# First full version of the two-direction graph-attention kernel: five hand-synchronised engine streams, pipelined over eight groups of four batches

A Trainium2 kernel in raw Bass, reviewed for correctness before it was run.

## The reference

~~~python
import numpy as np
import jax
import jax.numpy as jnp
def _softmax(x, axis=-1):
    return jax.nn.softmax(x, axis=axis)
def _gelu(x):
    return jax.nn.gelu(x, approximate=True)
def _silu(x):
    return jax.nn.silu(x)
def _sigmoid(x):
    return jax.nn.sigmoid(x)
def _layernorm(x, axis=-1, eps=1e-05):
    m = jnp.mean(x, axis=axis, keepdims=True)
    v = jnp.var(x, axis=axis, keepdims=True)
    return (x - m) / jnp.sqrt(v + eps)
def _scatter_add(tgt, idx, src, axis=0):
    return tgt.at[idx].add(src)
def _segment_sum(src, seg, n):
    return jax.ops.segment_sum(src, seg, n)
kernel_name = 'mk_cond_seq_d1_seqx_r2_a1fec1'
def setup_inputs(seed: int=0):
    np.random.seed(seed)
    _w = jnp.asarray
    def _rec_inputs():
        import jax
        import jax.numpy as jnp
        _rk = jax.random.key(seed)
        x = 1.648e-05 + 1 * jax.random.normal(jax.random.fold_in(_rk, 1), (32, 128, 512), jnp.float32)
        _lenS = 128 - jax.random.randint(jax.random.fold_in(_rk, 7), (32,), 0, max(1, 128 // 4) + 1, jnp.int32)
        _lenS2 = 128 - jax.random.randint(jax.random.fold_in(_rk, 8), (32,), 0, max(1, 128 // 4) + 1, jnp.int32)
        cond_1024 = 0.00191187 + 0.999416 * jax.random.normal(jax.random.fold_in(_rk, 11), (32, 512), jnp.float32)
        _validS = jnp.arange(128)[None, :] < _lenS[:, None]
        _validS2 = jnp.arange(128)[None, :] < _lenS2[:, None]
        _causal = jnp.tril(jnp.ones((128, 128), dtype=bool))
        mask_BxSxSx11_ik0 = jnp.where(jnp.ones((32, 128, 128, 11), dtype=bool), 0, 1).astype(jnp.int32)
        return (x, cond_1024, mask_BxSxSx11_ik0)
    x, cond_1024, mask_BxSxSx11_ik0 = _rec_inputs()
    def _L0_cond_setup():
        import jax, jax.numpy as jnp
        import numpy as np
        NONGT = 20
        H = 16
        NEG = -9000000000000000.0
        def _gat_attention(self_feat, cond_adj, label_bias, Wq, bq, Wk, bk, Wout, bout):
            B, N, F = self_feat.shape
            ng = min(NONGT, N)
            dh = F // H
            kv = self_feat[:, :ng]
            qh = (self_feat @ Wq.T + bq).reshape(B, N, H, dh)
            kh = (kv @ Wk.T + bk).reshape(B, ng, H, dh)
            aff = jnp.einsum('bnhd,bmhd->bnhm', qh, kh) * (1.0 / np.sqrt(dh))
            mask = cond_adj[:, :, None, :] > 0
            aff = jnp.where(mask, aff, NEG) + label_bias[:, :, None, :]
            w = jax.nn.softmax(aff, axis=-1)
            out_t = jnp.einsum('bnhm,bmf->bnhf', w, kv)
            out = jnp.einsum('bnhf,hgf->bnhg', out_t, Wout) + bout.reshape(H, F // H)
            return out.reshape(B, N, F)
        def _forward(v, q, adj, W_self, b_self, w_bias, b_bias, Wq, bq, Wk, bk, Wout, bout):
            adj_f = adj.astype(jnp.float32)
            exp_v = v
            row_zero = exp_v.sum(-1) == 0
            q_exp = jnp.where(row_zero[..., None], 0.0, q[:, None, :])
            vcq = jnp.concatenate([exp_v, q_exp], axis=-1)
            self_feat = vcq @ W_self.T + b_self
            output = self_feat
            for d in range(2):
                A = adj_f if d == 0 else jnp.swapaxes(adj_f, 1, 2)
                A = A[:, :, :NONGT, :]
                cond = A.sum(-1)
                vb = A @ w_bias + b_bias
                output = output + _gat_attention(self_feat, cond, vb, Wq[d], bq[d], Wk[d], bk[d], Wout[d], bout[d])
            rel = jax.nn.relu(output)
            return exp_v + rel
        key = jax.random.key(seed)
        ks = jax.random.split(key, 8)
        B, N, L, F, Q = (128, 36, 11, 512, 512)
        IN = F + Q
        s = 0.02
        return {'v': jax.random.normal(ks[0], (B, N, F), jnp.float32), 'q': jax.random.normal(ks[1], (B, Q), jnp.float32), 'adj': jax.random.randint(ks[2], (B, N, N, L), 0, 2, jnp.int32), 'W_self': jax.random.normal(ks[3], (F, IN), jnp.float32) * s, 'b_self': jnp.zeros((F,), jnp.float32), 'w_bias': jax.random.normal(ks[4], (L,), jnp.float32) * s, 'b_bias': jnp.zeros((), jnp.float32), 'Wq': jax.random.normal(ks[5], (2, F, F), jnp.float32) * s, 'bq': jnp.zeros((2, F), jnp.float32), 'Wk': jax.random.normal(ks[6], (2, F, F), jnp.float32) * s, 'bk': jnp.zeros((2, F), jnp.float32), 'Wout': jax.random.normal(ks[7], (2, H, F // H, F), jnp.float32) * s, 'bout': jnp.zeros((2, F), jnp.float32)}
    _L0_cond_all = _L0_cond_setup()
    _L0_cond_in = {k: v for k, v in _L0_cond_all.items() if k in ('W_self', 'b_self', 'w_bias', 'b_bias', 'Wq', 'bq', 'Wk', 'bk', 'Wout', 'bout')}
    del _L0_cond_all
    return {'x': x, 'cond_1024': cond_1024, 'mask_BxSxSx11_ik0': mask_BxSxSx11_ik0, 'L0_cond_W_self': _L0_cond_in['W_self'], 'L0_cond_b_self': _L0_cond_in['b_self'], 'L0_cond_w_bias': _L0_cond_in['w_bias'], 'L0_cond_b_bias': _L0_cond_in['b_bias'], 'L0_cond_Wq': _L0_cond_in['Wq'], 'L0_cond_bq': _L0_cond_in['bq'], 'L0_cond_Wk': _L0_cond_in['Wk'], 'L0_cond_bk': _L0_cond_in['bk'], 'L0_cond_Wout': _L0_cond_in['Wout'], 'L0_cond_bout': _L0_cond_in['bout']}
def reference(x, cond_1024, mask_BxSxSx11_ik0, L0_cond_W_self, L0_cond_b_self, L0_cond_w_bias, L0_cond_b_bias, L0_cond_Wq, L0_cond_bq, L0_cond_Wk, L0_cond_bk, L0_cond_Wout, L0_cond_bout):
    import jax
    import jax.numpy as jnp
    def _L0_cond_ref(v, q, adj, W_self, b_self, w_bias, b_bias, Wq, bq, Wk, bk, Wout, bout):
        import jax, jax.numpy as jnp
        import numpy as np
        NONGT = 20
        H = 16
        NEG = -9000000000000000.0
        def _gat_attention(self_feat, cond_adj, label_bias, Wq, bq, Wk, bk, Wout, bout):
            B, N, F = self_feat.shape
            ng = min(NONGT, N)
            dh = F // H
            kv = self_feat[:, :ng]
            qh = (self_feat @ Wq.T + bq).reshape(B, N, H, dh)
            kh = (kv @ Wk.T + bk).reshape(B, ng, H, dh)
            aff = jnp.einsum('bnhd,bmhd->bnhm', qh, kh) * (1.0 / np.sqrt(dh))
            mask = cond_adj[:, :, None, :] > 0
            aff = jnp.where(mask, aff, NEG) + label_bias[:, :, None, :]
            w = jax.nn.softmax(aff, axis=-1)
            out_t = jnp.einsum('bnhm,bmf->bnhf', w, kv)
            out = jnp.einsum('bnhf,hgf->bnhg', out_t, Wout) + bout.reshape(H, F // H)
            return out.reshape(B, N, F)
        def _forward(v, q, adj, W_self, b_self, w_bias, b_bias, Wq, bq, Wk, bk, Wout, bout):
            adj_f = adj.astype(jnp.float32)
            exp_v = v
            row_zero = exp_v.sum(-1) == 0
            q_exp = jnp.where(row_zero[..., None], 0.0, q[:, None, :])
            vcq = jnp.concatenate([exp_v, q_exp], axis=-1)
            self_feat = vcq @ W_self.T + b_self
            output = self_feat
            for d in range(2):
                A = adj_f if d == 0 else jnp.swapaxes(adj_f, 1, 2)
                A = A[:, :, :NONGT, :]
                cond = A.sum(-1)
                vb = A @ w_bias + b_bias
                output = output + _gat_attention(self_feat, cond, vb, Wq[d], bq[d], Wk[d], bk[d], Wout[d], bout[d])
            rel = jax.nn.relu(output)
            return exp_v + rel
        return _forward(v, q, adj, W_self, b_self, w_bias, b_bias, Wq, bq, Wk, bk, Wout, bout)
    x = _L0_cond_ref(x, cond_1024, mask_BxSxSx11_ik0, L0_cond_W_self, L0_cond_b_self, L0_cond_w_bias, L0_cond_b_bias, L0_cond_Wq, L0_cond_bq, L0_cond_Wk, L0_cond_bk, L0_cond_Wout, L0_cond_bout)
    return x
_drawn_inputs = setup_inputs
def setup_inputs(seed=0):
    import zlib
    import numpy as np
    out = dict(_drawn_inputs(seed))
    spreads = {'L0_cond_b_self': (0.0, 0.1),
     'L0_cond_bq': (0.0, 0.1),
     'L0_cond_bk': (0.0, 0.1),
     'L0_cond_bout': (0.0, 0.1)}
    factors = {}
    for name, (base, spread) in spreads.items():
        noise = np.random.default_rng([zlib.crc32(name.encode()), seed]).standard_normal(out[name].shape)
        drawn = base * np.exp(spread * noise) if base else spread * noise
        out[name] = jnp.asarray(drawn.astype(out[name].dtype))
    for name, factor in factors.items():
        out[name] = (out[name] * factor).astype(out[name].dtype)
    return out
~~~

## The kernel

A first version; none has passed the check yet.

The kernel computes the self features, both directions of masked 16-head attention over the first 20 nodes, and the final relu plus residual, for 32 batches in 8 groups of 4. Large products run as three float32r passes on high and low parts. While the attention of group g runs, the projections of group g+1 are computed and the input of group g+2 is fetched and split into high and low parts. All ordering is by explicit semaphores, with three rotating PSUM banks for the projections and small SBUF rings for raw input, scores and weights.

~~~python
from contextlib import ExitStack
import numpy as np
import concourse.bass as bass
from concourse import mybir
F32 = mybir.dt.float32
F32R = mybir.dt.float32r
I32 = mybir.dt.int32
ALU = mybir.AluOpType
ACT = mybir.ActivationFunctionType
AX_X = mybir.AxisListType.X
P = 128
NEG = -9000000000000000.0
def cond_gat_kernel(nc, xT, x, condT, adj, WvT, WqqT, b_self, w_bias, b_bias, WqT, bq, WkT, bk,
                    WoT, bout, out):
    GROUPS, FC, _, TOK = xT.shape
    B, N, F = x.shape
    D = WqT.shape[0]
    GB = B // GROUPS
    L = w_bias.shape[1]
    M = adj.shape[2] // (GB * D * L)
    MP = 32
    DH = 32
    H = F // DH
    HC = P // DH
    HP = H // 2
    HM = H * M
    SCALE = float(1.0 / np.sqrt(DH))
    assert N == P and F == FC * P and TOK == GB * N and GB == HC and D * 2 * MP == P
    BIG = 3
    U_NZ = 0
    U_SF = 1
    U_K = U_SF + FC
    U_Q = U_K + D
    U_V = U_Q + D * FC
    UNITS = U_V + D
    USES = [len(range(k, UNITS, BIG)) for k in range(BIG)]
    T_RING, W_RING, X_RING, RAW_RING = 3, 2, GB, 2
    with ExitStack() as ctx:
        def sb(name, shape, dt=F32):
            return ctx.enter_context(nc.sbuf_tensor(name, shape, dt))
        def sem(name):
            return ctx.enter_context(nc.semaphore(name))
        wv_hi, wv_lo = sb("wv_hi", [P, FC, F], F32R), sb("wv_lo", [P, FC, F], F32R)
        wq_hi = [sb(f"wq_hi{d}", [P, FC, F], F32R) for d in range(D)]
        wq_lo = [sb(f"wq_lo{d}", [P, FC, F], F32R) for d in range(D)]
        wk = sb("wk", [P, D, FC, F])
        wo = sb("wo", [P, D, FC, F])
        cond_hilo = sb("cond_hilo", [P, F], F32R)
        bself_c = sb("bself_c", [P, FC])
        bq_c = sb("bq_c", [P, D, FC])
        bk_c = sb("bk_c", [P, D, FC])
        bout_r = sb("bout_r", [P, D, F])
        wb_r = sb("wb_r", [P, L])
        bb_r = sb("bb_r", [P, 1])
        ident = sb("ident", [P, P])
        ident_r = sb("ident_r", [P, P], F32R)
        ones_r = sb("ones_r", [P, P], F32R)
        batch_of = sb("batch_of", [P, B])
        x_raw = sb("x_raw", [P, RAW_RING, TOK])
        x_hi, x_lo = sb("x_hi", [P, FC, TOK], F32R), sb("x_lo", [P, FC, TOK], F32R)
        x_tok = sb("x_tok", [P, X_RING, F])
        nz_rows = sb("nz_rows", [P, TOK], F32R)
        sf_hi = [sb(f"sf_hi{p}", [P, FC, TOK], F32R) for p in range(2)]
        sf_lo = [sb(f"sf_lo{p}", [P, FC, TOK], F32R) for p in range(2)]
        keys = sb("keys", [P, FC, GB, MP])
        qT = sb("qT", [P, D, FC, TOK])
        k_bd = sb("k_bd", [P, D, FC, GB, HC * M])
        v_bd = sb("v_bd", [P, GB, HP, 2 * DH])
        adj_sb = sb("adj_sb", [P, GB * D * M, L], I32)
        prod = sb("prod", [P, GB * D * M // 2, L])
        count = sb("count", [P, GB * D * M])
        label = sb("label", [P, GB * D * M])
        comb = sb("comb", [P, GB, D, M])
        t = [sb(f"t{k}", [P, D * H, M]) for k in range(T_RING)]
        t_max = [sb(f"t_max{k}", [P, D * H]) for k in range(T_RING)]
        t_sum = [sb(f"t_sum{k}", [P, D * H]) for k in range(T_RING)]
        t_inv = [sb(f"t_inv{k}", [P, D * H]) for k in range(T_RING)]
        w = [sb(f"w{k}", [P, HP, D, 2, MP]) for k in range(W_RING)]
        wT = [sb(f"wT{k}", [P, 2, 4, N]) for k in range(W_RING)]
        cond_sb = keys[:].rearrange("p c b m -> p c (b m)")
        stage = [qT[:, d, :, :] for d in range(2)]
        big = [ctx.enter_context(nc.psum_tensor(f"big{k}", [P, 512], F32)) for k in range(BIG)]
        aff = [ctx.enter_context(nc.psum_tensor(f"aff{d}", [P, 512], F32)) for d in range(D)]
        wt_ps = [ctx.enter_context(nc.psum_tensor(f"wt_ps{k}", [P, 512], F32)) for k in range(2)]
        out_ps = ctx.enter_context(nc.psum_tensor("out_ps", [P, 512], F32))
        stage_full = [sem(f"stage_full{k}") for k in range(2)]
        stage_used = [sem(f"stage_used{k}") for k in range(2)]
        small_full = sem("small_full")
        cond_full = sem("cond_full")
        wk_full, wo_full = sem("wk_full"), sem("wo_full")
        consts = sem("consts")
        zeroed = sem("zeroed")
        cond_ready = sem("cond_ready")
        cond_rounded = sem("cond_rounded")
        wv_ready, wq_ready = sem("wv_ready"), sem("wq_ready")
        w_rounded = sem("w_rounded")
        raw_full = [sem(f"raw_full{k}") for k in range(RAW_RING)]
        x_hi_done, x_lo_done = sem("x_hi_done"), sem("x_lo_done")
        nz_done = sem("nz_done")
        big_done = sem("big_done")
        bank_free = [sem(f"bank_free{k}") for k in range(BIG)]
        sf_hi_done, sf_done = sem("sf_hi_done"), sem("sf_done")
        keys_done = sem("keys_done")
        k_done, v_done, q_done = sem("k_done"), sem("v_done"), sem("q_done")
        adj_full = sem("adj_full")
        adj_step, adj_read, comb_done = sem("adj_step"), sem("adj_read"), sem("comb_done")
        aff_done = sem("aff_done")
        t_added, t_maxed, t_shifted, t_exped = sem("t_added"), sem("t_maxed"), sem("t_shifted"), sem("t_exped")
        t_summed, t_inverted = sem("t_summed"), sem("t_inverted")
        w_done = sem("w_done")
        wt_done, wt_copied = sem("wt_done"), sem("wt_copied")
        pv_done, result_done = sem("pv_done"), sem("result_done")
        xtok_full = [sem(f"xtok_full{k}") for k in range(X_RING)]
        stored = [sem(f"stored{k}") for k in range(X_RING)]
        SMALLS = 7
        def pipeline(eng, step):
            with eng.Fori(0, GROUPS // 2 - 1) as i:
                step(i * 2, 0, True)
                step(i * 2 + 1, 1, True)
            step(GROUPS - 2, 0, True)
            step(GROUPS - 1, 1, False)
        block = ctx.enter_context(nc.Block())
        @block.sync
        def _(sp):
            def load_raw(g, c):
                if not (isinstance(g, int) and g == 0 and c < RAW_RING):
                    sp.wait_ge(x_lo_done, g * FC + (c - RAW_RING + 1))
                src = xT[g, c] if isinstance(g, int) else xT[bass.ds(g, 1), c]
                sp.dma_start(x_raw[:, c % RAW_RING, :], src.rearrange("a p t -> (a p) t") if not isinstance(g, int) else src
                             ).then_inc(raw_full[c % RAW_RING], 16)
            def load_adj(g):
                if not (isinstance(g, int) and g == 0):
                    sp.wait_ge(adj_read, g)
                src = adj[g] if isinstance(g, int) else adj[bass.ds(g, 1)].rearrange("a p t -> (a p) t")
                sp.dma_start(adj_sb[:].rearrange("p a l -> p (a l)"), src).then_inc(adj_full, 16)
            sp.dma_start(cond_sb[:, :, 0:B], condT.rearrange("(c p) b -> p c b", p=P)).then_inc(cond_full, 16)
            sp.dma_start(cond_sb[:, :, B:2 * B], condT.rearrange("(c p) b -> p c b", p=P)).then_inc(cond_full, 16)
            sp.dma_start(stage[0], WqqT.rearrange("(c p) f -> p c f", p=P)).then_inc(stage_full[0], 16)
            load_raw(0, 0)
            load_raw(0, 1)
            sp.dma_start(stage[1], WvT.rearrange("(c p) f -> p c f", p=P)).then_inc(stage_full[1], 16)
            load_raw(0, 2)
            load_raw(0, 3)
            sp.dma_start(bself_c[:], b_self).then_inc(small_full, 16)
            sp.dma_start(bq_c[:], bq).then_inc(small_full, 16)
            sp.dma_start(bk_c[:], bk).then_inc(small_full, 16)
            sp.dma_start(bout_r[:, 0, :], bout[0:1, :].partition_broadcast(P)).then_inc(small_full, 16)
            sp.dma_start(bout_r[:, 1, :], bout[1:2, :].partition_broadcast(P)).then_inc(small_full, 16)
            sp.dma_start(wb_r[:], w_bias.partition_broadcast(P)).then_inc(small_full, 16)
            sp.dma_start(bb_r[:], b_bias.partition_broadcast(P)).then_inc(small_full, 16)
            load_adj(0)
            sp.dma_start(wk[:].rearrange("p d c f -> p (d c) f"), WkT.rearrange("d (c p) f -> p (d c) f", p=P)).then_inc(wk_full, 16)
            for d in range(D):
                sp.wait_ge(stage_used[d], 1)
                sp.dma_start(stage[d], WqT[d].rearrange("(c p) f -> p c f", p=P)).then_inc(stage_full[d], 16)
            load_raw(1, 0)
            load_raw(1, 1)
            sp.dma_start(wo[:].rearrange("p d c f -> p (d c) f"), WoT.rearrange("d (c p) f -> p (d c) f", p=P)).then_inc(wo_full, 16)
            load_raw(1, 2)
            load_raw(1, 3)
            def step(g, parity, more):
                for s in range(X_RING):
                    if not isinstance(g, int) or g > 0:
                        sp.wait_ge(stored[s], g * 16)
                    src = x[g * GB + s] if isinstance(g, int) else \
                        x[bass.ds(g * GB + s, 1)].rearrange("a n f -> (a n) f")
                    sp.dma_start(x_tok[:, s, :], src).then_inc(xtok_full[s], 16)
                if more:
                    load_adj(g + 1)
                    if not isinstance(g, int) or g + 2 < GROUPS:
                        for c in range(FC):
                            load_raw(g + 2, c)
                for s in range(X_RING):
                    sp.wait_ge(result_done, g * GB + s + 1)
                    dst = out[g * GB + s] if isinstance(g, int) else \
                        out[bass.ds(g * GB + s, 1)].rearrange("a n f -> (a n) f")
                    sp.dma_start(dst, x_tok[:, s, :]).then_inc(stored[s], 16)
            pipeline(sp, step)
            for s in range(X_RING):
                sp.wait_ge(stored[s], 16 * GROUPS)
        @block.tensor
        def _(pe):
            def bank(g, j):
                k = j % BIG
                if not isinstance(g, int) or g > 0 or j >= BIG:
                    pe.wait_ge(bank_free[k], g * USES[k] + j // BIG)
                return big[k]
            def nonzero_rows(g):
                ps = bank(g, U_NZ)
                for c in range(FC):
                    pe.wait_ge(x_hi_done, g * FC + c + 1)
                    nc.tensor.matmul(ps[:], ones_r[:], x_hi[:, c, :], start=(c == 0), stop=False)
                    pe.wait_ge(x_lo_done, g * FC + c + 1)
                    mm = nc.tensor.matmul(ps[:], ones_r[:], x_lo[:, c, :], start=False, stop=(c == FC - 1))
                mm.then_inc(big_done, 1)
            def three_pass(ps, w_hi, w_lo, a_hi, a_lo, o, last):
                cols = slice(o * P, (o + 1) * P)
                for c in range(FC):
                    nc.tensor.matmul(ps[:], w_hi[:, c, cols], a_hi[:, c, :], start=(c == 0), stop=False)
                    nc.tensor.matmul(ps[:], w_hi[:, c, cols], a_lo[:, c, :], start=False, stop=False)
                    mm = nc.tensor.matmul(ps[:], w_lo[:, c, cols], a_hi[:, c, :], start=False,
                                          stop=(last and c == FC - 1))
                return mm
            def self_features(g, o):
                ps = bank(g, U_SF + o)
                three_pass(ps, wv_hi, wv_lo, x_hi, x_lo, o, False)
                if o == 0:
                    pe.wait_ge(nz_done, g + 1)
                nc.tensor.matmul(ps[:], cond_hilo[:, o * P:(o + 1) * P], nz_rows[:],
                                 start=False, stop=True).then_inc(big_done, 1)
            def key_rows(g, d):
                ps = bank(g, U_K + d)
                for o in range(FC):
                    for c in range(FC):
                        if o == 0 and d == 0:
                            pe.wait_ge(keys_done, g * FC + c + 1)
                        mm = nc.tensor.matmul(ps[:, o * GB * M:(o + 1) * GB * M], wk[:, d, c, o * P:(o + 1) * P],
                                              keys[:, c, :, 0:M], start=(c == 0), stop=(c == FC - 1))
                mm.then_inc(big_done, 1)
            def value_rows(g, d):
                ps = bank(g, U_V + d)
                for c in range(FC):
                    mm = nc.tensor.matmul(ps[:], keys[:, c, :, :].rearrange("p b m -> p (b m)"), wo[:, d, c, :],
                                          start=(c == 0), stop=(c == FC - 1))
                mm.then_inc(big_done, 1)
            def queries(g, parity, d, o):
                ps = bank(g, U_Q + d * FC + o)
                if d == 0 and o == 0:
                    pe.wait_ge(sf_done, (g + 1) * FC)
                three_pass(ps, wq_hi[d], wq_lo[d], sf_hi[parity], sf_lo[parity], o, True).then_inc(big_done, 1)
            def scores(g, b):
                if b == 0:
                    pe.wait_ge(k_done, (g + 1) * D)
                    pe.wait_ge(q_done, (g + 1) * D * FC)
                if not isinstance(g, int) or g * GB + b > 0:
                    pe.wait_ge(t_added, (g * GB + b) * D)
                for d in range(D):
                    for c in range(FC):
                        mm = nc.tensor.matmul(aff[d][:, c * HC * M:(c + 1) * HC * M],
                                              qT[:, d, c, b * N:(b + 1) * N], k_bd[:, d, c, b, :],
                                              start=True, stop=True)
                mm.then_inc(aff_done, 1)
            def turn_weights(g, b):
                pe.wait_ge(w_done, (g * GB + b + 1) * D)
                for k in range(2):
                    if b > 0:
                        pe.wait_ge(wt_copied, (g * GB + b - 1) * 2 + k + 1)
                    elif k == 0:
                        pe.wait_ge(wt_copied, g * GB * 2)
                    for r in range(4):
                        mm = nc.tensor.transpose(wt_ps[k][:, r * N:(r + 1) * N],
                                                 w[b % W_RING][:, k * 4 + r].rearrange("p d e m -> p (d e m)"),
                                                 ident[:])
                    mm.then_inc(wt_done, 1)
            def attend(g, parity, b):
                if b == 0:
                    pe.wait_ge(v_done, (g + 1) * D)
                if not isinstance(g, int) or g * GB + b > 0:
                    pe.wait_ge(result_done, g * GB + b)
                for c in range(FC):
                    nc.tensor.matmul(out_ps[:, c * P:(c + 1) * P], sf_hi[parity][:, c, b * N:(b + 1) * N],
                                     ident_r[:], start=True, stop=False)
                    nc.tensor.matmul(out_ps[:, c * P:(c + 1) * P], sf_lo[parity][:, c, b * N:(b + 1) * N],
                                     ident_r[:], start=False, stop=False)
                    if c % 2 == 0:
                        pe.wait_ge(wt_copied, (g * GB + b) * 2 + c // 2 + 1)
                    for e in range(2):
                        hp = 2 * c + e
                        mm = nc.tensor.matmul(out_ps[:, hp * 2 * DH:(hp + 1) * 2 * DH], wT[b % W_RING][:, hp // 4, hp % 4, :],
                                              v_bd[:, b, hp, :], start=False, stop=(e == 1))
                mm.then_inc(pv_done, 1)
            pe.wait_ge(cond_full, 32)
            pe.wait_ge(consts, 4)
            pe.wait_ge(stage_full[0], 16)
            for c in range(FC):
                mm = nc.tensor.matmul(out_ps[:], cond_sb[:, c, :], qT[:, 0, c, :], start=(c == 0), stop=(c == FC - 1))
            mm.then_inc(cond_ready, 1)
            nonzero_rows(0)
            pe.wait_ge(wv_ready, 2 * FC)
            pe.wait_ge(cond_rounded, 2)
            for o in range(FC):
                self_features(0, o)
            pe.wait_ge(wk_full, 16)
            for d in range(D):
                key_rows(0, d)
            for d in range(D):
                pe.wait_ge(wq_ready, 2 * FC * (d + 1))
                for o in range(FC):
                    queries(0, 0, d, o)
            pe.wait_ge(wo_full, 16)
            for d in range(D):
                value_rows(0, d)
            def step(g, parity, more):
                n, q = g + 1, 1 - parity
                if more:
                    nonzero_rows(n)
                scores(g, 0)
                if more:
                    self_features(n, 0)
                scores(g, 1)
                if more:
                    self_features(n, 1)
                scores(g, 2)
                if more:
                    self_features(n, 2)
                turn_weights(g, 0)
                if more:
                    self_features(n, 3)
                scores(g, 3)
                if more:
                    key_rows(n, 0)
                attend(g, parity, 0)
                if more:
                    key_rows(n, 1)
                turn_weights(g, 1)
                if more:
                    queries(n, q, 0, 0)
                    queries(n, q, 0, 1)
                attend(g, parity, 1)
                turn_weights(g, 2)
                if more:
                    queries(n, q, 0, 2)
                    queries(n, q, 0, 3)
                attend(g, parity, 2)
                turn_weights(g, 3)
                if more:
                    queries(n, q, 1, 0)
                    queries(n, q, 1, 1)
                attend(g, parity, 3)
                if more:
                    queries(n, q, 1, 2)
                    queries(n, q, 1, 3)
                    value_rows(n, 0)
                    value_rows(n, 1)
            pipeline(pe, step)
        @block.scalar
        def _(act):
            def round_x(g):
                if not isinstance(g, int) or g > 0:
                    act.wait_ge(big_done, (g - 1) * UNITS + U_SF + FC)
                for c in range(FC):
                    act.wait_ge(raw_full[c % RAW_RING], (g * FC // RAW_RING + c // RAW_RING + 1) * 16)
                    nc.scalar.activation(x_hi[:, c, :], x_raw[:, c % RAW_RING, :], ACT.Copy).then_inc(x_hi_done, 1)
            def sf_high(g, parity, o):
                ps = big[(U_SF + o) % BIG]
                act.wait_ge(big_done, g * UNITS + U_SF + o + 1)
                if o == 0 and (not isinstance(g, int) or g > 1):
                    act.wait_ge(pv_done, (g - 1) * GB)
                nc.scalar.activation(sf_hi[parity][:, o, :], ps[:], ACT.Identity,
                                     bias=bself_c[:, o:o + 1]).then_inc(sf_hi_done, 1)
                if o == 0 and (not isinstance(g, int) or g > 0):
                    act.wait_ge(big_done, g * UNITS)
                nc.scalar.activation(keys[:, o, :, :], ps[:].rearrange("p (b n) -> p b n", b=GB)[:, :, 0:MP],
                                     ACT.Identity, bias=bself_c[:, o:o + 1]).then_inc(keys_done, 1)
            def query_out(g, d, o):
                j = U_Q + d * FC + o
                act.wait_ge(big_done, g * UNITS + j + 1)
                if d == 0 and o == 0 and (not isinstance(g, int) or g > 0):
                    act.wait_ge(aff_done, g * GB)
                nc.scalar.activation(qT[:, d, o, :], big[j % BIG][:], ACT.Identity,
                                     bias=bq_c[:, d, o:o + 1]).then_inc(q_done, 1)
                act.wait_ge(q_done, g * D * FC + d * FC + o + 1)
                act.nop().then_inc(bank_free[j % BIG], 1)
            def exponent(g, b):
                act.wait_ge(t_shifted, g * GB + b + 1)
                nc.scalar.activation(t[b % T_RING][:], t[b % T_RING][:], ACT.Exp).then_inc(t_exped, 1)
            def weights_out(g, b):
                if b == 0:
                    act.wait_ge(pv_done, g * GB)
                elif b >= W_RING:
                    act.wait_ge(pv_done, g * GB + b - W_RING + 1)
                for k in range(2):
                    act.wait_ge(wt_done, (g * GB + b) * 2 + k + 1)
                    nc.scalar.activation(wT[b % W_RING][:, k, :, :].rearrange("p r n -> p (r n)"), wt_ps[k][:],
                                         ACT.Copy).then_inc(wt_copied, 1)
            round_x(0)
            act.wait_ge(stage_full[1], 16)
            for c in range(FC):
                nc.scalar.activation(wv_hi[:, c, :], qT[:, 1, c, :], ACT.Copy).then_inc(w_rounded, 1)
            act.wait_ge(small_full, 16 * SMALLS)
            for o in range(FC):
                sf_high(0, 0, o)
            for d in range(D):
                act.wait_ge(stage_full[d], 32)
                for c in range(FC):
                    nc.scalar.activation(wq_hi[d][:, c, :], qT[:, d, c, :], ACT.Copy).then_inc(w_rounded, 1)
            round_x(1)
            act.wait_ge(stage_used[0], 2)
            act.wait_ge(stage_used[1], 2)
            for d in range(D):
                for o in range(FC):
                    query_out(0, d, o)
            def step(g, parity, more):
                n, q = g + 1, 1 - parity
                if more:
                    sf_high(n, q, 0)
                exponent(g, 0)
                if more:
                    sf_high(n, q, 1)
                exponent(g, 1)
                if more:
                    sf_high(n, q, 2)
                weights_out(g, 0)
                exponent(g, 2)
                if more:
                    sf_high(n, q, 3)
                    if not isinstance(g, int) or g + 2 < GROUPS:
                        round_x(g + 2)
                exponent(g, 3)
                weights_out(g, 1)
                if more:
                    query_out(n, 0, 0)
                    query_out(n, 0, 1)
                weights_out(g, 2)
                if more:
                    query_out(n, 0, 2)
                    query_out(n, 0, 3)
                weights_out(g, 3)
                if more:
                    for o in range(FC):
                        query_out(n, 1, o)
            pipeline(act, step)
        @block.vector
        def _(dve):
            def nonzero(g):
                dve.wait_ge(big_done, g * UNITS + U_NZ + 1)
                sel = batch_of[:, g * GB:(g + 1) * GB] if isinstance(g, int) else batch_of[:, bass.ds(g * GB, GB)]
                nc.vector.scalar_tensor_tensor(
                    out=nz_rows[:].rearrange("p (b n) -> p b n", b=GB),
                    in0=big[U_NZ % BIG][:].rearrange("p (b n) -> p b n", b=GB), scalar=0.0,
                    in1=sel.unsqueeze(2).broadcast_to([P, GB, N]),
                    op0=ALU.not_equal, op1=ALU.mult).then_inc(nz_done, 1)
                dve.wait_ge(nz_done, g + 1)
                dve.nop().then_inc(bank_free[U_NZ % BIG], 1)
            def sf_low(g, parity, o):
                dve.wait_ge(keys_done, g * FC + o + 1)
                nc.vector.scalar_tensor_tensor(out=sf_lo[parity][:, o, :], in0=big[(U_SF + o) % BIG][:],
                                               scalar=bself_c[:, o:o + 1], in1=sf_hi[parity][:, o, :].bitcast(F32),
                                               op0=ALU.add, op1=ALU.subtract).then_inc(sf_done, 1)
                dve.wait_ge(sf_done, g * FC + o + 1)
                dve.nop().then_inc(bank_free[(U_SF + o) % BIG], 1)
            def keys_out(g, d):
                k = (U_K + d) % BIG
                dve.wait_ge(big_done, g * UNITS + U_K + d + 1)
                if d == 0 and (not isinstance(g, int) or g > 0):
                    dve.wait_ge(aff_done, g * GB)
                for j in range(HC):
                    rows = slice(j * DH, (j + 1) * DH)
                    last = nc.vector.tensor_tensor(
                        k_bd[rows, d, :, :, j * M:(j + 1) * M],
                        big[k][rows, 0:FC * GB * M].rearrange("p (c b m) -> p c b m", c=FC, b=GB),
                        bk_c[rows, d, :].unsqueeze(2).unsqueeze(3).broadcast_to([DH, FC, GB, M]), ALU.add)
                last.then_inc(k_done, 1)
                dve.wait_ge(k_done, g * D + d + 1)
                dve.nop().then_inc(bank_free[k], 1)
            def values_out(g, d):
                k = (U_V + d) % BIG
                dve.wait_ge(big_done, g * UNITS + U_V + d + 1)
                if d == 0 and (not isinstance(g, int) or g > 0):
                    dve.wait_ge(pv_done, g * GB)
                for b in range(GB):
                    src = slice(b * MP, (b + 1) * MP)
                    for e in range(2):
                        dst = slice((2 * d + e) * MP, (2 * d + e + 1) * MP)
                        last = nc.vector.tensor_tensor(
                            v_bd[dst, b, :, e * DH:(e + 1) * DH],
                            big[k][src, :].rearrange("p (h e g) -> p h e g", h=HP, e=2)[:, :, e, :],
                            bout_r[src, d, :].rearrange("p (h e g) -> p h e g", h=HP, e=2)[:, :, e, :], ALU.add)
                last.then_inc(v_done, 1)
                dve.wait_ge(v_done, g * D + d + 1)
                dve.nop().then_inc(bank_free[k], 1)
            def bias_and_max(g, b):
                dve.wait_ge(aff_done, g * GB + b + 1)
                if b == 0:
                    dve.wait_ge(w_done, g * GB * D)
                elif b >= T_RING:
                    dve.wait_ge(w_done, (g * GB + b - T_RING + 1) * D)
                if b == 0:
                    dve.wait_ge(comb_done, g + 1)
                for d in range(D):
                    nc.vector.scalar_tensor_tensor(
                        out=tt(g, b, t)[:, d * H:(d + 1) * H, :],
                        in0=aff[d][:, 0:HM].rearrange("p (h m) -> p h m", h=H), scalar=SCALE,
                        in1=comb[:, b, d, :].unsqueeze(1).broadcast_to([P, H, M]),
                        op0=ALU.mult, op1=ALU.add).then_inc(t_added, 1)
                dve.wait_ge(t_added, (g * GB + b + 1) * D)
                nc.vector.tensor_reduce(tt(g, b, t_max)[:], tt(g, b, t)[:], AX_X, ALU.max).then_inc(t_maxed, 1)
            def tt(g, b, ring):
                return ring[b % T_RING]
            def sum_and_invert(g, b):
                dve.wait_ge(t_exped, g * GB + b + 1)
                nc.vector.tensor_reduce(tt(g, b, t_sum)[:], tt(g, b, t)[:], AX_X, ALU.add).then_inc(t_summed, 1)
                dve.wait_ge(t_summed, g * GB + b + 1)
                nc.vector.reciprocal(tt(g, b, t_inv)[:], tt(g, b, t_sum)[:]).then_inc(t_inverted, 1)
            def result(g, b):
                dve.wait_ge(pv_done, g * GB + b + 1)
                dve.wait_ge(xtok_full[b], (g + 1) * 16)
                nc.vector.scalar_tensor_tensor(out=x_tok[:, b, :], in0=out_ps[:], scalar=0.0, in1=x_tok[:, b, :],
                                               op0=ALU.max, op1=ALU.add).then_inc(result_done, 1)
            def combine(g):
                HALF = GB * D * M // 2
                dve.wait_ge(adj_full, (g + 1) * 16)
                nc.vector.tensor_reduce(count[:], adj_sb[:], AX_X, ALU.add).then_inc(adj_step, 1)
                for k in range(2):
                    rng = slice(k * HALF, (k + 1) * HALF)
                    if k:
                        dve.wait_ge(adj_step, g * 7 + 3)
                    mul = nc.vector.tensor_tensor(prod[:], adj_sb[:, rng, :],
                                                  wb_r[:].unsqueeze(1).broadcast_to([P, HALF, L]), ALU.mult)
                    mul.then_inc(adj_step, 1)
                    dve.wait_ge(adj_step, g * 7 + 2 * k + 2)
                    nc.vector.tensor_reduce(label[:, rng], prod[:], AX_X, ALU.add).then_inc(adj_step, 1)
                dve.wait_ge(adj_step, g * 7 + 5)
                dve.nop().then_inc(adj_read, 1)
                nc.vector.tensor_scalar(count[:], count[:], 0.0, NEG, ALU.is_le, ALU.mult).then_inc(adj_step, 1)
                dve.wait_ge(adj_step, g * 7 + 6)
                nc.vector.scalar_tensor_tensor(out=comb[:].rearrange("p b d m -> p (b d m)"), in0=label[:],
                                               scalar=bb_r[:, 0:1], in1=count[:], op0=ALU.add, op1=ALU.add
                                               ).then_inc(adj_step, 1)
                dve.wait_ge(adj_step, g * 7 + 7)
                dve.nop().then_inc(comb_done, 1)
            def low_part(lo, hi, raw, done):
                nc.vector.tensor_tensor(lo, raw, hi.bitcast(F32), ALU.subtract).then_inc(done, 1)
            nc.vector.memset(k_bd[:], 0.0).then_inc(zeroed, 1)
            nc.vector.memset(v_bd[:], 0.0).then_inc(zeroed, 1)
            for k in range(W_RING):
                nc.vector.memset(w[k][:], 0.0).then_inc(zeroed, 1)
            dve.wait_ge(consts, 5)
            dve.wait_ge(zeroed, 2 + W_RING)
            nc.vector.tensor_copy(ident_r[:], ident[:]).then_inc(zeroed, 1)
            nc.vector.tensor_tensor(batch_of[:], ident[:, 0:B], ident[:, B:2 * B], ALU.add).then_inc(zeroed, 1)
            dve.wait_ge(zeroed, 4 + W_RING)
            dve.wait_ge(cond_ready, 1)
            nc.vector.tensor_copy(cond_hilo[:], out_ps[:]).then_inc(cond_rounded, 1)
            dve.wait_ge(cond_rounded, 1)
            nc.vector.tensor_tensor(cond_hilo[B:2 * B, :], out_ps[B:2 * B, :], cond_hilo[B:2 * B, :].bitcast(F32),
                                    ALU.subtract).then_inc(cond_rounded, 1)
            dve.nop().then_inc(stage_used[0], 1)
            for c in range(FC):
                dve.wait_ge(w_rounded, c + 1)
                low_part(wv_lo[:, c, :], wv_hi[:, c, :], qT[:, 1, c, :], wv_ready)
                dve.wait_ge(wv_ready, 2 * c + 1)
                dve.nop().then_inc(wv_ready, 1)
            dve.nop().then_inc(stage_used[1], 1)
            nonzero(0)
            dve.wait_ge(small_full, 16 * SMALLS)
            for o in range(FC):
                sf_low(0, 0, o)
            combine(0)
            for d in range(D):
                keys_out(0, d)
            for d in range(D):
                for c in range(FC):
                    dve.wait_ge(w_rounded, (d + 1) * FC + c + 1)
                    low_part(wq_lo[d][:, c, :], wq_hi[d][:, c, :], qT[:, d, c, :], wq_ready)
                    dve.wait_ge(wq_ready, d * 2 * FC + 2 * c + 1)
                    dve.nop().then_inc(wq_ready, 1)
                dve.nop().then_inc(stage_used[d], 1)
            for d in range(D):
                values_out(0, d)
            def step(g, parity, more):
                n, q = g + 1, 1 - parity
                if more:
                    nonzero(n)
                bias_and_max(g, 0)
                if more:
                    sf_low(n, q, 0)
                bias_and_max(g, 1)
                sum_and_invert(g, 0)
                if more:
                    sf_low(n, q, 1)
                bias_and_max(g, 2)
                sum_and_invert(g, 1)
                if more:
                    sf_low(n, q, 2)
                    sf_low(n, q, 3)
                sum_and_invert(g, 2)
                bias_and_max(g, 3)
                if more:
                    keys_out(n, 0)
                sum_and_invert(g, 3)
                result(g, 0)
                if more:
                    keys_out(n, 1)
                    combine(n)
                for b in range(1, GB):
                    result(g, b)
                if more:
                    for d in range(D):
                        values_out(n, d)
            pipeline(dve, step)
        @block.gpsimd
        def _(pool):
            def x_low(g):
                for c in range(FC):
                    pool.wait_ge(x_hi_done, g * FC + c + 1)
                    nc.gpsimd.tensor_tensor(x_lo[:, c, :], x_raw[:, c % RAW_RING, :], x_hi[:, c, :].bitcast(F32),
                                            ALU.subtract).then_inc(x_lo_done, 1)
            def shift(g, b):
                k = b % T_RING
                pool.wait_ge(t_maxed, g * GB + b + 1)
                nc.gpsimd.tensor_tensor(t[k][:], t[k][:], t_max[k][:].unsqueeze(2).broadcast_to([P, D * H, M]),
                                        ALU.subtract).then_inc(t_shifted, 1)
            def normalise(g, b):
                k = b % T_RING
                pool.wait_ge(t_inverted, g * GB + b + 1)
                if b == 0:
                    pool.wait_ge(wt_done, g * GB * 2)
                elif b >= W_RING:
                    pool.wait_ge(wt_done, (g * GB + b - W_RING + 1) * 2)
                for d in range(D):
                    rng = slice(d * H, (d + 1) * H)
                    nc.gpsimd.tensor_tensor(
                        w[b % W_RING][:, :, d, :, 0:M],
                        t[k][:, rng, :].rearrange("p (a e) m -> p a e m", e=2),
                        t_inv[k][:, rng].rearrange("p (a e) -> p a e", e=2).unsqueeze(3).broadcast_to([P, HP, 2, M]),
                        ALU.mult).then_inc(w_done, 1)
            nc.gpsimd.memset(ident[:], 0.0).then_inc(consts, 1)
            nc.gpsimd.memset(ones_r[:].bitcast(F32), 1.0).then_inc(consts, 1)
            nc.gpsimd.memset(cond_sb[:, :, 2 * B:P], 0.0).then_inc(consts, 1)
            pool.wait_ge(consts, 3)
            nc.gpsimd.affine_select(out=ident[:], in_=ident[:], compare_op=ALU.not_equal, fill=1.0, base=0,
                                    pattern=[[-1, P]], channel_multiplier=1).then_inc(consts, 1)
            pool.wait_ge(consts, 4)
            pool.nop().then_inc(consts, 1)
            x_low(0)
            pool.wait_ge(big_done, U_SF + FC)
            x_low(1)
            pool.wait_ge(zeroed, 2 + W_RING)
            def step(g, parity, more):
                shift(g, 0)
                shift(g, 1)
                normalise(g, 0)
                shift(g, 2)
                normalise(g, 1)
                normalise(g, 2)
                shift(g, 3)
                normalise(g, 3)
                if more and (not isinstance(g, int) or g + 2 < GROUPS):
                    x_low(g + 2)
            pipeline(pool, step)
_GROUPS = 8
def kernel(**inputs):
    import numpy as _np
    import concourse.bacc as _bacc
    from concourse import mybir as _mybir
    from concourse.bass_utils import run_bass_kernel_spmd as _run
    x = _np.asarray(inputs["x"])
    cond = _np.asarray(inputs["cond_1024"])
    adj = _np.asarray(inputs["mask_BxSxSx11_ik0"])
    W_self = _np.asarray(inputs["L0_cond_W_self"])
    b_self = _np.asarray(inputs["L0_cond_b_self"])
    w_bias = _np.asarray(inputs["L0_cond_w_bias"])
    b_bias = _np.asarray(inputs["L0_cond_b_bias"])
    Wq, bq = _np.asarray(inputs["L0_cond_Wq"]), _np.asarray(inputs["L0_cond_bq"])
    Wk, bk = _np.asarray(inputs["L0_cond_Wk"]), _np.asarray(inputs["L0_cond_bk"])
    Wout, bout = _np.asarray(inputs["L0_cond_Wout"]), _np.asarray(inputs["L0_cond_bout"])
    B, N, F = x.shape
    G, GB, M = _GROUPS, B // _GROUPS, 20
    D, L = Wq.shape[0], adj.shape[-1]
    xT = x.reshape(G, GB * N, F // 128, 128).transpose(0, 2, 3, 1)
    adj2 = _np.stack([adj[:, :, :M, :], adj[:, :M, :, :].transpose(0, 2, 1, 3)], axis=2)
    adj2 = adj2.reshape(G, GB, N, D * M * L).transpose(0, 2, 1, 3).reshape(G, N, GB * D * M * L)
    def by_feature(a):
        return _np.moveaxis(a.reshape(*a.shape[:-1], F // 128, 128), -1, 0)
    named = {
        "xT": xT, "x": x, "condT": cond.T, "adj": adj2, "WvT": W_self[:, :F].T, "WqqT": W_self[:, F:].T,
        "b_self": by_feature(b_self), "w_bias": w_bias.reshape(1, L), "b_bias": b_bias.reshape(1, 1),
        "WqT": Wq.transpose(0, 2, 1), "bq": by_feature(bq), "WkT": Wk.transpose(0, 2, 1), "bk": by_feature(bk),
        "WoT": Wout.reshape(D, F, F).transpose(0, 2, 1), "bout": bout,
    }
    nc = _bacc.Bacc("TRN2", target_bir_lowering=False, num_devices=1, dynamic_dma_scratch_size=1024)
    arrays, args = {}, []
    for name, a in named.items():
        a = _np.ascontiguousarray(a)
        arrays[f"in_{name}_dram"] = a
        args.append(nc.dram_tensor(f"in_{name}_dram", a.shape, _mybir.dt.from_np(a.dtype), kind="ExternalInput").ap())
    args.append(nc.dram_tensor("out_dram", (B, N, F), _mybir.dt.float32, kind="ExternalOutput").ap())
    cond_gat_kernel(nc, *args)
    r = _run(nc, [arrays], core_ids=[0])
    return r.results[0]["out_dram"]
~~~

## The check

The check is the build for the chip, then a run in the instruction-level simulator with its race detector on. The run must end, and the outputs must be finite and agree with the reference within bounds. The ways it can end:

A. it passes
B. a data race: two accesses to the same memory (SBUF, PSUM or DRAM) that nothing orders, a PSUM bank conflict among them
C. a semaphore race: a wait that different increments can meet, or an increment or clear that is not ordered with a wait and can change what the wait sees
D. deadlock or hang: instructions wait on each other for ever, whether the build finds the cycle, the simulator stops, or the run times out
E. NaN or inf turns up in an output or on the way
F. wrong values: finite, but they differ from the reference by more than the check allows
G. a read of memory that was never written or still holds another tile's data, or an access out of bounds
H. the build refuses the kernel: no space, an operand or instruction that the hardware rules do not allow, or a check of the builder such as low-precision accumulation
I. the chip stops the program with an error

## The review, before the run

**Space.** The SBUF tensors sum to about 227,900 bytes per partition. With `dynamic_dma_scratch_size=1024`, 224 KiB leaves 228,352, so they fit by a few hundred bytes. PSUM uses 3 + 2 + 2 + 1 = 8 banks, which is exactly all of them.

**Projection banks.** `UNITS` is 17 and `USES` is 6, 6, 5. PE issues units in ascending order in the prologue and in `step`, so `g * USES[k] + j // BIG` matches the release order. Unit j+3 starts only after unit j is freed, so releases by DVE and ACT on one `bank_free` are ordered. `sf_low` waits for `keys_done`, so ACT and DVE never read one bank together.

**Reuse.**
- `sf_hi`/`sf_lo`: guarded by `pv_done >= (g - 1) * GB`.
- `keys`: guarded by `big_done >= g * UNITS`.
- `k_bd` and `qT`: guarded by `aff_done`.
- `v_bd`: guarded by `pv_done`.
- `x_tok`: guarded by `stored` and `xtok_full`.
- Staging through `qT`: guarded by `stage_used`, 1 and then 2.
- `combine`: makes exactly seven `adj_step` increments per group.

**Accumulation.** By the Trainium skill's "PSUM — Partial Sum Buffer" page, a starting matmul clears the written-bits of the whole bank but not its data. In `attend` each 128-column block is finished before the next block starts, so this is harmless. `key_rows` and `scores` follow the same pattern.

**Values.** The mask input is all zero, so every score becomes NEG. The scaled scores vanish beside 9e15 in fp32, and softmax is uniform as in the reference. `bout` is folded into the values because the weights sum to one. Padding rows 20..31 meet zero weights from the memset of `w`.

**Build.** `ones_r` is filled through a float32 bitcast, and runtime expressions such as `g * FC // RAW_RING` feed waits. Either could be refused, but nothing shown says so.

**Raw input ring: the place that deserves the least trust.** `x_raw` has `RAW_RING` = 2 slots, while each group has `FC` = 4 chunks. Chunk 2 can load only after `x_low` has consumed chunk 0: `sp.wait_ge(x_lo_done, g * FC + (c - RAW_RING + 1))`. `round_x` and `x_low` for one group must therefore advance together.

In the prologue they do. Pool runs `x_low(0)` and `x_low(1)` with only a `big_done` wait between them, so `x_lo_done` reaches 8.

In `step` they do not. ACT's order is `exponent(g, 2)`, `sf_high(n, q, 3)`, `round_x(g + 2)`, `exponent(g, 3)`. Pool's order is `shift(g, 3)`, `normalise(g, 3)`, `x_low(g + 2)`.

First trip, g = 0:
1. SP loads chunks 0 and 1 of group 2, needing `x_lo_done` 7 and 8. Chunk 2 needs 2·4 + 1 = 9, and the count is 8.
2. ACT rounds chunks 0 and 1, then waits at chunk 2 for `raw_full[0] >= (4 + 1 + 1) * 16 = 96`. Slot 0 has been filled five times, so it holds 80.
3. The ninth `x_lo_done` comes from Pool's `x_low(2)`, which follows `normalise(0, 3)`. That waits for `t_inverted >= 4`.
4. The fourth `t_inverted` comes from DVE's `sum_and_invert(0, 3)`, which waits for `t_exped >= 4`.
5. The fourth `t_exped` is ACT's `exponent(0, 3)`, behind the `round_x(2)` that is stuck.

The cycle is ACT → SP → Pool → DVE → ACT. Each stream is in order, so none can pass its own wait. PE stops as well: `attend(0, 0, 1)` needs `result_done >= 1`, and `result(0, 0)` follows `sum_and_invert(0, 3)` on DVE.

Nothing breaks the cycle. `x_lo_done` is incremented only in `x_low`, and the second use of a slot always requires it. Timing does not matter. Placing Pool's `x_low(g + 2)` before `normalise(g, 3)`, moving ACT's `round_x(g + 2)` after `exponent(g, 3)`, or giving the ring four slots would each open it.

No unordered access turned up in the prologue or in the part of step 0 that executes, so the stall should be the first failure.

Chances: A 2%, B 3%, C 2%, D 83%, E 1%, F 1%, G 1%, H 6%, I 1%.

Forecast: D.

## The result

The version deadlocked.

~~~text
DeadlockException: Deadlock detected!
simulate(): machine quiescent with 13 timeline(s) still parked — deadlock:
  core 0 I-2163: parked on SemWait { wait: SyncWait { sync_type: semaphore, id: 115, ant_name: Some("raw_full0"), wait_mode: sem_ge_reg, wait_value: None, wait_reg: Some("Activation_tmp_2160") }, receive_overhead_ns: 8 }
  core 0 I-2165: parked on DeviceAcquire { device: Engine { engine: Activation, component: WAIT_STAGE }, role: OTHER, parts: DeviceParts { mask: 65535, mode: 0 } }
  core 0 I-2167: parked on DeviceAcquire { device: Engine { engine: Activation, component: WAIT_STAGE }, role: OTHER, parts: DeviceParts { mask: 65535, mode: 0 } }
  core 0 I-2810: parked on SemWait { wait: SyncWait { sync_type: semaphore, id: 138, ant_name: Some("t_exped"), wait_mode: sem_ge_reg, wait_value: None, wait_reg: Some("DVE_tmp_2785") }, receive_overhead_ns: 7 }
  core 0 I-2812: parked on DeviceAcquire { device: Engine { engine: DVE, component: WAIT_STAGE }, role: OTHER, parts: DeviceParts { mask: 65535, mode: 0 } }
  core 0 I-2815: parked on DeviceAcquire { device: Engine { engine: DVE, component: WAIT_STAGE }, role: OTHER, parts: DeviceParts { mask: 65535, mode: 0 } }
  core 0 I-3331: parked on SemWait { wait: SyncWait { sync_type: semaphore, id: 140, ant_name: Some("t_inverted"), wait_mode: sem_ge_reg, wait_value: None, wait_reg: Some("Pool_tmp_3325") }, receive_overhead_ns: 8 }
  core 0 I-3489: parked on SemWait { wait: SyncWait { sync_type: semaphore, id: 118, ant_name: Some("x_lo_done"), wait_mode: sem_ge_reg, wait_value: None, wait_reg: Some("SP_tmp_151") }, receive_overhead_ns: 0 }
  core 0 I-818: parked on DeviceAcquire { device: Engine { engine: PE, component: WAIT_STAGE }, role: OTHER, parts: DeviceParts { mask: 65535, mode: 0 } }
  core 0 I-818: parked on SemWait { wait: SyncWait { sync_type: semaphore, id: 145, ant_name: Some("result_done"), wait_mode: sem_ge_reg, wait_value: None, wait_reg: Some("PE_tmp_614") }, receive_overhead_ns: 29 }
  core 0 I-819: parked on DeviceAcquire { device: Engine { engine: PE, component: WAIT_STAGE }, role: OTHER, parts: DeviceParts { mask: 65535, mode: 0 } }
  core 0 I-821: parked on DeviceAcquire { device: Engine { engine: PE, component: WAIT_STAGE }, role: OTHER, parts: DeviceParts { mask: 65535, mode: 0 } }
  Core 0: DVE waits for ACT, ACT waits for SP, SP waits for PL, PL waits for DVE.
  The program has branches, so an instruction said to be still to come may never run.
[cut]
~~~

## The repair

A later version passed the same check. Against the failing version:

~~~diff
--- before.py
+++ after.py
@@ -335,10 +335,10 @@
             pipeline(pe, step)
         @block.scalar
         def _(act):
-            def round_x(g):
-                if not isinstance(g, int) or g > 0:
+            def round_x(g, chunks=range(FC)):
+                if 0 in chunks and (not isinstance(g, int) or g > 0):
                     act.wait_ge(big_done, (g - 1) * UNITS + U_SF + FC)
-                for c in range(FC):
+                for c in chunks:
                     act.wait_ge(raw_full[c % RAW_RING], (g * FC // RAW_RING + c // RAW_RING + 1) * 16)
                     nc.scalar.activation(x_hi[:, c, :], x_raw[:, c % RAW_RING, :], ACT.Copy).then_inc(x_hi_done, 1)
             def sf_high(g, parity, o):
@@ -404,17 +404,20 @@
                 exponent(g, 2)
                 if more:
                     sf_high(n, q, 3)
-                    if not isinstance(g, int) or g + 2 < GROUPS:
-                        round_x(g + 2)
                 exponent(g, 3)
                 weights_out(g, 1)
+                ahead = more and (not isinstance(g, int) or g + 2 < GROUPS)
                 if more:
                     query_out(n, 0, 0)
                     query_out(n, 0, 1)
+                if ahead:
+                    round_x(g + 2, [0, 1])
                 weights_out(g, 2)
                 if more:
                     query_out(n, 0, 2)
                     query_out(n, 0, 3)
+                if ahead:
+                    round_x(g + 2, [2, 3])
                 weights_out(g, 3)
                 if more:
                     for o in range(FC):
~~~

## Which parts matter

Each of these was run through the same check:

- only the part of the repair at lines 338 to 341 (from `def round_x(g):`) of the failing version: deadlocked, as before
- only the part of the repair at lines 407 to 411 (from `if not isinstance(g, int) or g + 2 < GROUPS:`) of the failing version: deadlocked, as before
- the repair without its part at lines 414 to 414 (from `weights_out(g, 2)`) of the failing version: deadlocked, as before
- the repair without its part at lines 418 to 418 (from `weights_out(g, 3)`) of the failing version: deadlocked, as before

## Why

**The fault.** `x_raw` has `RAW_RING` = 2 slots and a group has `FC` = 4 chunks. SP may load a group's third chunk only after Pool has taken the low part of its first: `sp.wait_ge(x_lo_done, g * FC + (c - RAW_RING + 1))`. ACT's `round_x` and Pool's `x_low` for one group must therefore alternate. Inside `step` they could not.

Code order in the two streams:
- ACT: `exponent(g, 2)`, `sf_high(n, q, 3)`, `round_x(g + 2)`, `exponent(g, 3)`, `weights_out(g, 1)`.
- Pool: `shift(g, 3)`, `normalise(g, 3)`, `x_low(g + 2)`.

**Counts in the first trip, g = 0.** The prologue leaves `x_lo_done` at 8.
1. SP loads chunks 0 and 1 of group 2, which need 7 and 8. Chunk 2 needs 2·4 + 1 = 9, so SP parks on `x_lo_done`.
2. ACT rounds chunks 0 and 1. At chunk 2 it needs `raw_full[0]` at (4 + 1 + 1)·16 = 96. That slot has been filled five times, giving 80. ACT parks ahead of `exponent(0, 3)`.
3. DVE's `sum_and_invert(0, 3)` needs `t_exped` at 4, and `exponent(0, 3)` makes the fourth increment.
4. Pool's `normalise(0, 3)` needs `t_inverted` at 4, which DVE has not made. The ninth `x_lo_done` is in `x_low(2)`, after it.

This is the tool's cycle: "DVE waits for ACT, ACT waits for SP, SP waits for PL, PL waits for DVE." The waits it lists for these four streams are on `t_exped`, `raw_full0`, `x_lo_done` and `t_inverted`. PE is a victim: `attend` for b = 1 waits on `result_done`, and `result(0, 0)` follows `sum_and_invert(0, 3)` on DVE. The message hides the wait values in registers, so the numbers come from the code. Since the waits in trip 0 already cannot be met, no later trip is reached.

**The repair.** The decisive change is that no `round_x(g + 2)` stands before `exponent(g, 3)` any more. The fourth `t_exped` can then happen, DVE inverts, Pool finishes `normalise(g, 3)` and enters `x_low(g + 2)`, and slots are released as ACT fills `x_hi`. This is a cure: the cycle is gone, and the whole version passed.

**What the runs of parts show.**
- Lines 338 to 341 alone only give `round_x` a `chunks` argument. The call stays where it was, so the same cycle remains.
- Lines 407 to 411 alone remove the call and put nothing in its place. `x_hi_done` then stays at 8 and Pool's `x_low(2)` waits for 9.
- Without the part at 414, chunks 0 and 1 are never rounded. ACT waits for chunk 2's load, SP for the ninth `x_lo_done`, and Pool for the ninth `x_hi_done`, which only ACT makes.
- Without the part at 418, `x_hi_done` stops at 10, and Pool's third chunk needs 11.

For the last three, the places of the new stalls are read from the code; the runs report only a deadlock.

So both new calls are needed because the rounding work must be done somewhere. That does not show the split is needed. One whole `round_x(g + 2)` directly after `exponent(g, 3)` opens the same cycle on paper: Pool's `normalise(0, 3)` then needs only `t_inverted` 4 and `wt_done` 4, and neither depends on ACT work after that point (not run). The test `0 in chunks` merely avoids repeating the `big_done` wait for the second half, and no run isolates it.

## On a chip

It would hang on a chip too, since the code forms a closed circle of semaphore waits across four streams that each run in order, whatever the timing. The Trainium skill's "Debugging Trainium Hangs" page lists an unsatisfiable set of semaphore waits as a usual cause of kernel-level hangs, and says that an execute which outlives the timeout returns `NRT_TIMEOUT` or status 1204; no chip run is shown.

## The review in hindsight

The review was right. The deciding step was setting ACT's order beside Pool's and then counting: `x_lo_done` stands at 8 where chunk 2 needs 9, and `raw_full[0]` holds 80 where ACT needs 96. The tool's cycle and PE's park on `result_done` match its list exactly.

One of its remedies is flawed. It says "giving the ring four slots would each open it", and as ordering that holds. But a slot of `x_raw` is 512 float32 values, 2,048 bytes per partition, so two more slots cost 4,096 bytes. The review's own space count leaves about 450 bytes, so that remedy would not fit without freeing something else (not run). Its suggestion to move `round_x(g + 2)` after `exponent(g, 3)` is the direction the repair took. The repair also split the call in two, which the review did not ask for and no run shows to be necessary.

## What to carry to other kernels

When a ring has fewer slots than one call consumes, slots must be freed and refilled while that call is still running. Write the in-order streams of the engines involved side by side and check that nothing the slot-freeing engine needs first stands, in another stream, behind a wait for a refilled slot. A prologue that runs the same two routines without that dependence does not clear the loop body. Count the first trip with real semaphore values: here 8 against 9, with the ninth increment dependent on work behind the stuck call, settled it.
